# A change to a kernel

A Trainium2 kernel in Tile. Each change is traced through the code before it is run; then its result is given, and at the end why.

## The inputs

The reference program's inputs, by name, type and shape:

~~~text
x: float32 [2, 256, 64, 64]
L0_conv_w_qkv: float32 [768, 256]
L0_conv_w_proj: float32 [256, 256]
L1_conv_g_w: float32 [256, 256]
L1_conv_g_b: float32 [256]
L1_conv_theta_w: float32 [64, 64]
L1_conv_theta_b: float32 [64]
L1_conv_phi_w: float32 [64, 192]
L1_conv_phi_b: float32 [64]
L1_conv_W_w: float32 [256, 256]
L1_conv_W_b: float32 [256]
L1_conv_bn_gamma: float32 [256]
L1_conv_bn_beta: float32 [256]
L1_conv_bn_mean: float32 [256]
L1_conv_bn_var: float32 [256]
~~~

## The kernel

This version passes the check below.

~~~python
import math
from contextlib import ExitStack
import concourse.bass as bass
import concourse.tile as tile
from concourse import mybir
from concourse._compat import with_exitstack
from concourse.masks import make_identity
F32 = mybir.dt.float32
BF16 = mybir.dt.bfloat16
AF = mybir.ActivationFunctionType
ALU = mybir.AluOpType
AX = mybir.AxisListType
B, C, HH, WW = 2, 256, 64, 64
N = HH * WW
HEADS, D = 8, 32
QH = 4
QUADS = HEADS // QH
CM = C // 4
M = N // 4
P = 128
NC = C // P
NB = 512
NI = N // NB
NJ = N // P
EPS = 1e-5
G_B, W_B, GAMMA, BETA, MEAN, VAR, THETA_B, PHI_B = 0, 2, 4, 6, 8, 10, 12, 13
NPAR = 14
@with_exitstack
def conv_attention(
    ctx: ExitStack,
    tc: tile.TileContext,
    x: bass.AP,
    wqk: bass.AP,
    wv: bass.AP,
    wproj: bass.AP,
    gw: bass.AP,
    ww: bass.AP,
    thetaw: bass.AP,
    phiw: bass.AP,
    params: bass.AP,
    out: bass.AP,
):
    nc = tc.nc
    scale = 1.0 / math.sqrt(D)
    const = ctx.enter_context(tc.tile_pool(name="const", bufs=1))
    big = ctx.enter_context(tc.tile_pool(name="big", bufs=1))
    qkv = ctx.enter_context(tc.tile_pool(name="qkv", bufs=2))
    work = ctx.enter_context(tc.tile_pool(name="work", bufs=2))
    probs = ctx.enter_context(tc.tile_pool(name="probs", bufs=4))
    ps_s = ctx.enter_context(tc.tile_pool(name="ps_s", bufs=2, space=bass.MemoryType.PSUM))
    ps_m = ctx.enter_context(tc.tile_pool(name="ps_m", bufs=1, space=bass.MemoryType.PSUM))
    ps_a = ctx.enter_context(tc.tile_pool(name="ps_a", bufs=1, space=bass.MemoryType.PSUM))
    def scores(name):
        return ps_s.tile([P, 2, NB], F32, tag="s", name=name)
    def scratch(name):
        return ps_m.tile([P, 2, NB], F32, tag="m", name=name)
    def accumulator(which, name):
        return ps_a.tile([P, NB], F32, tag=which, name=name)
    wqk_sb = const.tile([P, NC, QUADS, 2, P], F32, name="wqk_sb")
    wv_sb = const.tile([P, NC, C], F32, name="wv_sb")
    wproj_sb = const.tile([P, NC, C], F32, name="wproj_sb")
    gw_sb = const.tile([P, NC, C], F32, name="gw_sb")
    ww_sb = const.tile([P, NC, C], F32, name="ww_sb")
    theta_w = const.tile([CM, 2 * CM], F32, name="theta_w")
    phi_w = const.tile([P, NC, 2 * CM], F32, name="phi_w")
    par = const.tile([P, NPAR], F32, name="par")
    def load_x(b):
        t = big.tile([P, NC, N], F32, tag="x", name=f"x{b}")
        src = x[b].rearrange("(o p) n -> p o n", p=P)
        for i in range(4):
            cols = bass.ts(i, N // 4)
            nc.sync.dma_start(out=t[:, :, cols], in_=src[:, :, cols])
        return t
    nc.scalar.dma_start(out=wqk_sb, in_=wqk.rearrange("(o p) a t m -> p o a t m", p=P))
    nc.scalar.dma_start(out=wv_sb, in_=wv.rearrange("(o p) m -> p o m", p=P))
    x_sb = load_x(0)
    nc.scalar.dma_start(out=wproj_sb, in_=wproj.rearrange("(o p) m -> p o m", p=P))
    nc.scalar.dma_start(out=gw_sb, in_=gw.rearrange("(o p) m -> p o m", p=P))
    nc.scalar.dma_start(out=ww_sb, in_=ww.rearrange("(o p) m -> p o m", p=P))
    nc.scalar.dma_start(out=theta_w, in_=thetaw)
    nc.scalar.dma_start(out=par, in_=params)
    nc.gpsimd.memset(phi_w[0:CM, 0, :], 0.0)
    nc.scalar.dma_start(out=phi_w[CM:P, 0, :], in_=phiw[0 : P - CM, :])
    nc.scalar.dma_start(out=phi_w[:, 1, :], in_=phiw[P - CM :, :])
    ident = const.tile([P, P], F32, name="ident")
    make_identity(nc, ident)
    ident_b = const.tile([P, P], BF16, name="ident_b")
    nc.vector.tensor_copy(ident_b, ident)
    ones = const.tile([P, P], F32, name="ones")
    nc.gpsimd.memset(ones, 1.0)
    ones_b = const.tile([P, P], BF16, name="ones_b")
    nc.vector.tensor_copy(ones_b, ones)
    bn_scale = const.tile([P, NC], F32, name="bn_scale")
    bn_shift = const.tile([P, NC], F32, name="bn_shift")
    nc.vector.tensor_scalar_add(bn_scale, par[:, VAR : VAR + NC], EPS)
    nc.scalar.activation(bn_scale, bn_scale, AF.Sqrt)
    nc.vector.reciprocal(bn_scale, bn_scale)
    nc.vector.tensor_mul(bn_scale, bn_scale, par[:, GAMMA : GAMMA + NC])
    nc.vector.tensor_sub(bn_shift, par[:, W_B : W_B + NC], par[:, MEAN : MEAN + NC])
    nc.vector.tensor_mul(bn_shift, bn_shift, bn_scale)
    nc.vector.tensor_add(bn_shift, bn_shift, par[:, BETA : BETA + NC])
    terms = {}
    for heads in (QH, 2):
        terms[heads] = [
            const.tile([P, NB // P, heads, P // heads], BF16, name=f"terms{heads}_{i}")
            for i in range(2)
        ]
        for t in terms[heads]:
            nc.gpsimd.memset(t, 0.0)
    def negated_rows(name, n, neg):
        t = terms[neg.shape[2]][n % 2]
        rest = work.tile([P, NB // P, QH], F32, tag="rest", name=f"rest_{name}")
        rest = rest[:, :, : neg.shape[2]]
        nc.vector.tensor_copy(t[:, :, :, 0], neg)
        nc.vector.tensor_sub(rest, neg, t[:, :, :, 0])
        nc.vector.tensor_copy(t[:, :, :, 1], rest)
        nc.vector.tensor_sub(rest, rest, t[:, :, :, 1])
        nc.vector.tensor_copy(t[:, :, :, 2], rest)
        pt = scratch(f"pt_{name}")
        for j in range(NB // P):
            nc.tensor.matmul(
                pt[:, 0, bass.ts(j, P)],
                t[:, j].rearrange("p h d -> p (h d)"),
                ident_b,
                start=True,
                stop=True,
            )
        rows = work.tile([P, NB], BF16, tag="rows", name=f"rows_{name}", bufs=3)
        nc.vector.tensor_copy(rows, pt[:, 0, :])
        return rows
    def prepare(b, qd, x_sb, done):
        n = f"{b}_{qd}"
        q = qkv.tile([P, N], F32, tag="q", name=f"q_{n}")
        k = qkv.tile([P, N], F32, tag="k", name=f"k_{n}")
        v = qkv.tile([P, NJ, QH, D], F32, tag="v", name=f"v_{n}")
        done[:] = [q, k, v]
        for i in range(NI):
            cols = bass.ts(i, NB)
            pq = scratch(f"pq_{n}_{i}")
            for t in range(2):
                for c in range(NC):
                    nc.tensor.matmul(
                        pq[:, t, :],
                        wqk_sb[:, c, qd, t, :],
                        x_sb[:, c, cols],
                        start=(c == 0),
                        stop=(c == NC - 1),
                    )
            nc.scalar.copy(q[:, cols], pq[:, 0, :])
            nc.vector.tensor_copy(k[:, cols], pq[:, 1, :])
            yield
        for g in range(NJ // 8):
            pv = scratch(f"pv_{n}_{g}")
            for j in range(8):
                for c in range(NC):
                    nc.tensor.matmul(
                        pv[:, j // 4, bass.ts(j % 4, P)],
                        x_sb[:, c, bass.ts(8 * g + j, P)],
                        wv_sb[:, c, bass.ts(qd, P)],
                        start=(c == 0),
                        stop=(c == NC - 1),
                    )
            nc.vector.tensor_copy(
                v[:, bass.ts(g, 8)].rearrange("p j h d -> p (j h d)"),
                pv.rearrange("p t m -> p (t m)"),
            )
            yield
    def maxima(b, qd, i, q, k, n, done):
        part = work.tile([P, NB // P, QH, NI], F32, tag="part", name=f"part_{b}_{qd}_{i}")
        for g in range(NB // P):
            for j in range(NI):
                for pair in (1, 0):
                    ps = scratch(f"ps_{b}_{qd}_{i}_{g}_{j}_{pair}")
                    for t in range(2):
                        rows = bass.ts(2 * pair + t, D)
                        nc.tensor.matmul(
                            ps[:, t, :],
                            q[rows, bass.ds(i * NB + g * P, P)],
                            k[rows, bass.ts(j, NB)],
                            start=True,
                            stop=True,
                        )
                    nc.vector.tensor_reduce(
                        part[:, g, bass.ts(pair, 2), j], ps, AX.X, ALU.max
                    )
                    yield
        neg = work.tile([P, NB // P, QH], F32, tag="neg", name=f"neg_{b}_{qd}_{i}")
        nc.vector.tensor_reduce(neg, part, AX.X, ALU.max, negate=True)
        done.append(negated_rows(f"{b}_{qd}_{i}", n, neg))
    def all_maxima(b, quads, done):
        for qd in range(QUADS):
            for i in range(NI):
                q, k, _ = quads[qd]
                yield from maxima(b, qd, i, q, k, qd * NI + i, done)
    def advance(steps, n=1):
        for _ in range(n):
            next(steps, None)
    def attend(b, qd, quads, rows, y, maxes, behind):
        q, k, v = quads[qd]
        waiting = None
        acc, den = [], []
        def score(s, pair, i, j):
            for t in range(2):
                h = 2 * pair + t
                nc.tensor.matmul(
                    s[:, t, :],
                    k[bass.ts(h, D), bass.ts(j, P)],
                    q[bass.ts(h, D), bass.ts(i, NB)],
                    start=True,
                    stop=False,
                )
        def subtract(s, pair, i):
            for t in range(2):
                h = 2 * pair + t
                nc.tensor.matmul(
                    s[:, t, :],
                    ones_b[bass.ts(h, D), :],
                    rows[qd * NI + i][bass.ts(h, D), :],
                    start=False,
                    stop=True,
                )
        def exponentials(s, pair, i, j):
            p = probs.tile([P, 2, NB], F32, tag="p", name=f"p_{b}_{qd}_{i}_{j}_{pair}")
            nc.scalar.activation(p, s, AF.Exp, scale=scale)
            return p
        def weigh(i, j, p):
            if j == 0:
                acc[:] = [accumulator("acc", f"acc_{b}_{qd}_{i}")]
            for h in range(QH):
                nc.tensor.matmul(
                    acc[0][bass.ts(h, D), :],
                    v[:, j, h, :],
                    p[h // 2][:, h % 2, :],
                    start=(j == 0),
                    stop=(j == NJ - 1),
                )
        def add(i, j, p):
            if j == 0:
                den[:] = [accumulator("den", f"den_{b}_{qd}_{i}")]
            for h in range(QH):
                nc.tensor.matmul(
                    den[0][bass.ts(h, D), :],
                    ones[:, :D],
                    p[h // 2][:, h % 2, :],
                    start=(j == 0),
                    stop=(j == NJ - 1),
                )
        def normalize(i):
            num = work.tile([P, NB], F32, tag="num", name=f"num_{b}_{qd}_{i}", bufs=1)
            r = work.tile([P, NB], F32, tag="r", name=f"r_{b}_{qd}_{i}", bufs=1)
            nc.vector.tensor_copy(num, acc[0])
            nc.scalar.copy(r, den[0])
            yield
            for c in range(8):
                cols = bass.ts(c, NB // 8)
                nc.vector.reciprocal(r[:, cols], r[:, cols])
                yield
            nc.gpsimd.tensor_mul(y[:, qd, bass.ts(i, NB)], num, r)
        normal = iter(())
        for i in range(NI):
            for j in range(NJ):
                s = scores(f"s_{b}_{qd}_{i}_{j}_0")
                score(s, 0, i, j)
                advance(maxes)
                subtract(s, 0, i)
                p = [exponentials(s, 0, i, j)]
                if waiting is not None:
                    weigh(*waiting)
                s = scores(f"s_{b}_{qd}_{i}_{j}_1")
                score(s, 1, i, j)
                advance(maxes)
                subtract(s, 1, i)
                p.append(exponentials(s, 1, i, j))
                if waiting is not None:
                    add(*waiting)
                    if waiting[1] == NJ - 1:
                        normal = normalize(waiting[0])
                waiting = (i, j, p)
                advance(normal)
                if j % 2 == 1:
                    advance(behind)
        weigh(*waiting)
        add(*waiting)
        for _ in normalize(NI - 1):
            pass
    def project(b, y, x_sb):
        for i in range(NI):
            cols = bass.ts(i, NB)
            s = scores(f"proj_{b}_{i}")
            for o in range(NC):
                for c in range(NC):
                    nc.tensor.matmul(
                        s[:, o, :],
                        wproj_sb[:, c, bass.ts(o, P)],
                        y[:, c, cols],
                        start=(c == 0),
                        stop=(c == NC - 1),
                    )
            nc.vector.tensor_add(y[:, :, cols], s, x_sb[:, :, cols])
    def pooled(ap):
        return ap.rearrange("p (r a w b) -> p r w a b", a=2, w=WW // 2, b=2)
    def non_local(b, y, pump):
        theta = qkv.tile([P, N], F32, tag="q", name=f"theta_{b}")
        kv = qkv.tile([P, M + NC * M], F32, tag="k", name=f"kv_{b}")
        phi = kv[:, :M]
        wg = kv[:, M:].rearrange("p (m o) -> p m o", o=C)
        g = qkv.tile([P, NC, M], F32, tag="v", name=f"g_{b}")
        for i in range(NI):
            cols, small = bass.ts(i, NB), bass.ts(i, NB // 4)
            s = scores(f"tp_{b}_{i}")
            nc.tensor.matmul(s[:, 0, :], theta_w, y[:CM, 0, cols], start=True, stop=True)
            for c in range(NC):
                nc.tensor.matmul(
                    s[:, 1, :], phi_w[:, c, :], y[:, c, cols], start=(c == 0), stop=(c == NC - 1)
                )
            nc.scalar.activation(
                theta[:, cols], s[:, 0, :], AF.Identity, bias=par[:, THETA_B : THETA_B + 1]
            )
            nc.vector.tensor_reduce(
                phi[:, small].rearrange("p (r w) -> p r w", w=WW // 2),
                pooled(s[:, 1, :]),
                AX.XY,
                ALU.max,
            )
            nc.vector.tensor_scalar_add(
                phi[:, small], phi[:, small], par[:, PHI_B : PHI_B + 1]
            )
            s = scores(f"g_{b}_{i}")
            for o in range(NC):
                for c in range(NC):
                    nc.tensor.matmul(
                        s[:, o, :],
                        gw_sb[:, c, bass.ts(o, P)],
                        y[:, c, cols],
                        start=(c == 0),
                        stop=(c == NC - 1),
                    )
                nc.vector.tensor_reduce(
                    g[:, o, small].rearrange("p (r w) -> p r w", w=WW // 2),
                    pooled(s[:, o, :]),
                    AX.XY,
                    ALU.max,
                )
                nc.vector.tensor_scalar_add(
                    g[:, o, small], g[:, o, small], par[:, G_B + o : G_B + o + 1]
                )
            pump(2)
        for t in range(M // P // 2):
            a = accumulator(("acc", "den")[t % 2], f"wg_{b}_{t}")
            for j in range(2):
                for c in range(NC):
                    nc.tensor.matmul(
                        a[:, bass.ts(j, C)],
                        g[:, c, bass.ts(2 * t + j, P)],
                        ww_sb[:, c, :],
                        start=(c == 0),
                        stop=(c == NC - 1),
                    )
            nc.scalar.copy(
                wg[:, bass.ts(t, 2), :].rearrange("p m o -> p (m o)"), a
            )
        negs = []
        for i in range(NI):
            neg = work.tile([P, NB // P, 2], F32, tag="neg1", name=f"neg1_{b}_{i}", bufs=NI)
            for g2 in range(NB // P // 2):
                pair = [scores(f"f_{b}_{i}_{g2}_{h}") for h in range(2)]
                for j in range(M // NB):
                    for h in range(2):
                        half = bass.ts(h, CM)
                        nc.tensor.matmul(
                            pair[h][:, j, :],
                            theta[half, bass.ds(i * NB + (2 * g2 + h) * P, P)],
                            phi[half, bass.ts(j, NB)],
                            start=True,
                            stop=True,
                        )
                for h in range(2):
                    nc.vector.tensor_reduce(
                        neg[:, 2 * g2 + h, 0:1], pair[h], AX.XY, ALU.max, negate=True
                    )
                pump(2)
            nc.vector.tensor_copy(neg[:, :, 1], neg[:, :, 0])
            negs.append(neg)
        dst = out[b].rearrange("(o p) n -> p o n", p=P)
        last = M // P // 2 - 1
        acc, waiting = {}, None
        def weigh(i, t, p):
            if t == 0:
                acc[i] = [accumulator(w, f"y_{b}_{i}_{w}") for w in ("acc", "den")]
                acc[i].append(p)
            else:
                total = probs.tile([P, 2, NB], F32, tag="p", name=f"sum_{b}_{i}_{t}")
                nc.gpsimd.tensor_add(total, acc[i][NC], p)
                acc[i][NC] = total
            for j in range(2):
                edge = dict(start=(t == 0 and j == 0), stop=(t == last and j == 1))
                for o in range(NC):
                    nc.tensor.matmul(
                        acc[i][o], wg[:, 2 * t + j, bass.ts(o, P)], p[:, j, :], **edge
                    )
            if t == last:
                finish.append(i)
        finish = []
        def result(i):
            cols = bass.ts(i, NB)
            den = scratch(f"den1_{b}_{i}")
            for j in range(2):
                nc.tensor.matmul(
                    den[:, 0, :], ones, acc[i][NC][:, j, :], start=(j == 0), stop=(j == 1)
                )
            r = work.tile([P, NB], F32, tag="r", name=f"r1_{b}_{i}", bufs=1)
            z = probs.tile([P, NC, NB], F32, tag="p", name=f"z_{b}_{i}")
            nc.vector.reciprocal(r, den[:, 0, :])
            for o in range(NC):
                nc.vector.scalar_tensor_tensor(
                    z[:, o, :], acc[i][o], bn_scale[:, o : o + 1], r, ALU.mult, ALU.mult
                )
                nc.vector.scalar_tensor_tensor(
                    z[:, o, :], z[:, o, :], bn_shift[:, o : o + 1], y[:, o, cols], ALU.add, ALU.add
                )
            nc.sync.dma_start(out=dst[:, :, cols], in_=z)
        later = negated_rows(f"l1_{b}_0", 0, negs[0])
        for i in range(NI):
            rows = later
            for t in range(last + 1):
                s = scores(f"f2_{b}_{i}_{t}")
                for h in range(2):
                    half = bass.ts(h, CM)
                    nc.tensor.matmul(
                        s[:, h, :],
                        phi[half, bass.ts(2 * t + h, P)],
                        theta[half, bass.ts(i, NB)],
                        start=True,
                        stop=False,
                    )
                for h in range(2):
                    half = bass.ts(h, CM)
                    nc.tensor.matmul(
                        s[:, h, :], ones_b[half, :], rows[half, :], start=False, stop=True
                    )
                p = probs.tile([P, 2, NB], F32, tag="p", name=f"p1_{b}_{i}_{t}")
                nc.scalar.activation(p, s, AF.Exp)
                if waiting is not None:
                    weigh(*waiting)
                waiting = (i, t, p)
                if finish:
                    result(finish.pop())
                if t == 1 and i + 1 < NI:
                    later = negated_rows(f"l1_{b}_{i + 1}", i + 1, negs[i + 1])
                pump(2)
        weigh(*waiting)
        result(finish.pop())
    class Quads(list):
        def __init__(self, b, x_sb):
            self.made = [[] for _ in range(QUADS)]
            self.steps = [prepare(b, qd, x_sb, self.made[qd]) for qd in range(QUADS)]
        def __getitem__(self, qd):
            for _ in self.steps[qd]:
                pass
            return self.made[qd]
    def begin(b, x_sb):
        quads, rows = Quads(b, x_sb), []
        return quads, rows, all_maxima(b, quads, rows)
    LEAD = 3
    PIECES = (NB // P) * NI * (QH // 2)
    now = begin(0, x_sb)
    advance(now[2], PIECES + 2 * LEAD)
    for b in range(B):
        y = big.tile([P, NC, N], F32, tag="y", name=f"y{b}")
        quads, rows, maxes = now
        for qd in range(QUADS):
            behind = quads.steps[qd + 1] if qd + 1 < QUADS else iter(())
            attend(b, qd, quads, rows, y, maxes, behind)
        project(b, y, x_sb)
        if b + 1 < B:
            x_sb = load_x(b + 1)
            now = begin(b + 1, x_sb)
            def warm(quads=now[0], maxes=now[2]):
                for _ in quads.steps[0]:
                    yield
                for _ in range(PIECES + 2 * LEAD):
                    advance(maxes)
                    yield
            w = warm()
            non_local(b, y, lambda n, w=w: advance(w, n))
            for _ in w:
                pass
        else:
            non_local(b, y, lambda n: None)
_OUT = (B, C, HH, WW)
def _layouts(i):
    import numpy as np
    def t(w):
        return np.ascontiguousarray(np.asarray(w).T)
    def channels(v):
        v = np.asarray(v)
        if v.shape[0] < P:
            v = np.tile(v, P // v.shape[0])
        return v.reshape(-1, P).T
    wt = t(i["L0_conv_w_qkv"])
    q, k = (wt[:, s * C : (s + 1) * C].reshape(C, QUADS, P) for s in range(2))
    names = ["g_b", "W_b", "bn_gamma", "bn_beta", "bn_mean", "bn_var", "theta_b", "phi_b"]
    return {
        "x": np.ascontiguousarray(i["x"]).reshape(B, C, N),
        "wqk": np.ascontiguousarray(np.stack([q, k], axis=2)),
        "wv": np.ascontiguousarray(wt[:, 2 * C :]),
        "wproj": t(i["L0_conv_w_proj"]),
        "gw": t(i["L1_conv_g_w"]),
        "ww": t(i["L1_conv_W_w"]),
        "thetaw": np.tile(t(i["L1_conv_theta_w"]), (1, 2)),
        "phiw": np.tile(t(i["L1_conv_phi_w"]), (1, 2)),
        "params": np.ascontiguousarray(
            np.concatenate([channels(i["L1_conv_" + n]) for n in names], axis=1)
        ),
    }
def kernel(**inputs):
    import concourse.bacc as bacc
    from concourse.bass_utils import run_bass_kernel_spmd
    nc = bacc.Bacc("TRN2", target_bir_lowering=False, num_devices=1)
    arrays, args = {}, []
    for name, a in _layouts(inputs).items():
        arrays[f"in_{name}_dram"] = a
        args.append(
            nc.dram_tensor(
                f"in_{name}_dram", a.shape, mybir.dt.from_np(a.dtype), kind="ExternalInput"
            ).ap()
        )
    args.append(nc.dram_tensor("out_0_dram", (B, C, N), F32, kind="ExternalOutput").ap())
    with tile.TileContext(nc) as tc:
        conv_attention(tc, *args)
    r = run_bass_kernel_spmd(nc, [arrays], core_ids=[0])
    return r.results[0]["out_0_dram"].reshape(_OUT)
~~~

## The check

Each version is built for the chip and then run in the instruction-level simulator with its race detector on. The run must end, and the outputs must be finite and agree with the reference within bounds. A version can fail by a data race, a semaphore race, a deadlock, NaN or inf, wrong values, a read of memory that it has not written, or a refusal by the build. The simulator fills memory that was never written with NaN and refuses most reads of bytes that still belong to an earlier tile. Tile gives a tile its slot at its first write; tiles of one tag take their slots in the order in which the code first writes them, while other ready work may be reordered; a deadlock over slots is found when the kernel is built.

## Change 1, to the kernel above

~~~diff
--- before.py
+++ after.py
@@ -44,18 +44,19 @@
     scale = 1.0 / math.sqrt(D)
     const = ctx.enter_context(tc.tile_pool(name="const", bufs=1))
     big = ctx.enter_context(tc.tile_pool(name="big", bufs=1))
+    xs = ctx.enter_context(tc.tile_pool(name="xs", bufs=2))
     qkv = ctx.enter_context(tc.tile_pool(name="qkv", bufs=2))
     work = ctx.enter_context(tc.tile_pool(name="work", bufs=2))
-    probs = ctx.enter_context(tc.tile_pool(name="probs", bufs=4))
+    probs = ctx.enter_context(tc.tile_pool(name="probs", bufs=6))
     ps_s = ctx.enter_context(tc.tile_pool(name="ps_s", bufs=2, space=bass.MemoryType.PSUM))
-    ps_m = ctx.enter_context(tc.tile_pool(name="ps_m", bufs=1, space=bass.MemoryType.PSUM))
+    ps_m = ctx.enter_context(tc.tile_pool(name="ps_m", bufs=3, space=bass.MemoryType.PSUM))
     ps_a = ctx.enter_context(tc.tile_pool(name="ps_a", bufs=1, space=bass.MemoryType.PSUM))
     def scores(name):
         return ps_s.tile([P, 2, NB], F32, tag="s", name=name)
     def scratch(name):
-        return ps_m.tile([P, 2, NB], F32, tag="m", name=name)
-    def accumulator(which, name):
-        return ps_a.tile([P, NB], F32, tag=which, name=name)
+        return ps_m.tile([P, NB], F32, tag="m", name=name)
+    def accumulator(name):
+        return ps_a.tile([P, NB], F32, tag="a", name=name)
     wqk_sb = const.tile([P, NC, QUADS, 2, P], F32, name="wqk_sb")
     wv_sb = const.tile([P, NC, C], F32, name="wv_sb")
     wproj_sb = const.tile([P, NC, C], F32, name="wproj_sb")
@@ -64,16 +65,14 @@
     theta_w = const.tile([CM, 2 * CM], F32, name="theta_w")
     phi_w = const.tile([P, NC, 2 * CM], F32, name="phi_w")
     par = const.tile([P, NPAR], F32, name="par")
-    def load_x(b):
-        t = big.tile([P, NC, N], F32, tag="x", name=f"x{b}")
-        src = x[b].rearrange("(o p) n -> p o n", p=P)
-        for i in range(4):
-            cols = bass.ts(i, N // 4)
-            nc.sync.dma_start(out=t[:, :, cols], in_=src[:, :, cols])
+    def load_x(b, i, name):
+        t = xs.tile([P, NC, NB], F32, tag="x", name=f"x_{name}_{b}_{i}")
+        nc.sync.dma_start(
+            out=t, in_=x[b].rearrange("(o p) n -> p o n", p=P)[:, :, bass.ts(i, NB)]
+        )
         return t
     nc.scalar.dma_start(out=wqk_sb, in_=wqk.rearrange("(o p) a t m -> p o a t m", p=P))
     nc.scalar.dma_start(out=wv_sb, in_=wv.rearrange("(o p) m -> p o m", p=P))
-    x_sb = load_x(0)
     nc.scalar.dma_start(out=wproj_sb, in_=wproj.rearrange("(o p) m -> p o m", p=P))
     nc.scalar.dma_start(out=gw_sb, in_=gw.rearrange("(o p) m -> p o m", p=P))
     nc.scalar.dma_start(out=ww_sb, in_=ww.rearrange("(o p) m -> p o m", p=P))
@@ -119,16 +118,16 @@
         pt = scratch(f"pt_{name}")
         for j in range(NB // P):
             nc.tensor.matmul(
-                pt[:, 0, bass.ts(j, P)],
+                pt[:, bass.ts(j, P)],
                 t[:, j].rearrange("p h d -> p (h d)"),
                 ident_b,
                 start=True,
                 stop=True,
             )
         rows = work.tile([P, NB], BF16, tag="rows", name=f"rows_{name}", bufs=3)
-        nc.vector.tensor_copy(rows, pt[:, 0, :])
+        nc.vector.tensor_copy(rows, pt)
         return rows
-    def prepare(b, qd, x_sb, done):
+    def prepare(b, qd, done):
         n = f"{b}_{qd}"
         q = qkv.tile([P, N], F32, tag="q", name=f"q_{n}")
         k = qkv.tile([P, N], F32, tag="k", name=f"k_{n}")
@@ -136,69 +135,66 @@
         done[:] = [q, k, v]
         for i in range(NI):
             cols = bass.ts(i, NB)
-            pq = scratch(f"pq_{n}_{i}")
-            for t in range(2):
+            xc = load_x(b, i, f"qkv{qd}")
+            for t, to in enumerate((q, k)):
+                pq = scratch(f"pq_{n}_{i}_{t}")
                 for c in range(NC):
                     nc.tensor.matmul(
-                        pq[:, t, :],
-                        wqk_sb[:, c, qd, t, :],
-                        x_sb[:, c, cols],
-                        start=(c == 0),
-                        stop=(c == NC - 1),
-                    )
-            nc.scalar.copy(q[:, cols], pq[:, 0, :])
-            nc.vector.tensor_copy(k[:, cols], pq[:, 1, :])
-            yield
-        for g in range(NJ // 8):
-            pv = scratch(f"pv_{n}_{g}")
-            for j in range(8):
+                        pq, wqk_sb[:, c, qd, t, :], xc[:, c, :], start=(c == 0), stop=(c == NC - 1)
+                    )
+                nc.scalar.copy(to[:, cols], pq)
+                yield
+            pv = scratch(f"pv_{n}_{i}")
+            for j in range(NB // P):
                 for c in range(NC):
                     nc.tensor.matmul(
-                        pv[:, j // 4, bass.ts(j % 4, P)],
-                        x_sb[:, c, bass.ts(8 * g + j, P)],
+                        pv[:, bass.ts(j, P)],
+                        xc[:, c, bass.ts(j, P)],
                         wv_sb[:, c, bass.ts(qd, P)],
                         start=(c == 0),
                         stop=(c == NC - 1),
                     )
-            nc.vector.tensor_copy(
-                v[:, bass.ts(g, 8)].rearrange("p j h d -> p (j h d)"),
-                pv.rearrange("p t m -> p (t m)"),
-            )
+            nc.scalar.copy(v[:, bass.ts(i, NB // P)].rearrange("p j h d -> p (j h d)"), pv)
             yield
     def maxima(b, qd, i, q, k, n, done):
         part = work.tile([P, NB // P, QH, NI], F32, tag="part", name=f"part_{b}_{qd}_{i}")
-        for g in range(NB // P):
-            for j in range(NI):
+        for j in range(NI):
+            for g in range(NB // P):
                 for pair in (1, 0):
-                    ps = scratch(f"ps_{b}_{qd}_{i}_{g}_{j}_{pair}")
-                    for t in range(2):
-                        rows = bass.ts(2 * pair + t, D)
+                    for h in (2 * pair, 2 * pair + 1):
+                        ps = scratch(f"ps_{b}_{qd}_{i}_{g}_{j}_{h}")
                         nc.tensor.matmul(
-                            ps[:, t, :],
-                            q[rows, bass.ds(i * NB + g * P, P)],
-                            k[rows, bass.ts(j, NB)],
+                            ps,
+                            q[bass.ts(h, D), bass.ds(i * NB + g * P, P)],
+                            k[bass.ts(h, D), bass.ts(j, NB)],
                             start=True,
                             stop=True,
                         )
-                    nc.vector.tensor_reduce(
-                        part[:, g, bass.ts(pair, 2), j], ps, AX.X, ALU.max
-                    )
+                        nc.vector.tensor_reduce(part[:, g, h, j : j + 1], ps, AX.X, ALU.max)
                     yield
         neg = work.tile([P, NB // P, QH], F32, tag="neg", name=f"neg_{b}_{qd}_{i}")
         nc.vector.tensor_reduce(neg, part, AX.X, ALU.max, negate=True)
         done.append(negated_rows(f"{b}_{qd}_{i}", n, neg))
-    def all_maxima(b, quads, done):
-        for qd in range(QUADS):
+    QUAD = [(b, qd) for b in range(B) for qd in range(QUADS)]
+    made = {w: [] for w in QUAD}
+    steps = {w: prepare(*w, made[w]) for w in QUAD}
+    rows = []
+    def all_maxima():
+        for w in QUAD:
+            if w != QUAD[0]:
+                for _ in steps[w]:
+                    pass
             for i in range(NI):
-                q, k, _ = quads[qd]
-                yield from maxima(b, qd, i, q, k, qd * NI + i, done)
+                yield from maxima(*w, i, *made[w][:2], len(rows), rows)
+    maxes = all_maxima()
     def advance(steps, n=1):
         for _ in range(n):
             next(steps, None)
-    def attend(b, qd, quads, rows, y, maxes, behind):
-        q, k, v = quads[qd]
+    def attend(b, qd, y, behind):
+        q, k, v = made[b, qd]
+        first = QUAD.index((b, qd)) * NI
         waiting = None
-        acc, den = [], []
+        acc, sums = [], {}
         def score(s, pair, i, j):
             for t in range(2):
                 h = 2 * pair + t
@@ -215,7 +211,7 @@
                 nc.tensor.matmul(
                     s[:, t, :],
                     ones_b[bass.ts(h, D), :],
-                    rows[qd * NI + i][bass.ts(h, D), :],
+                    rows[first + i][bass.ts(h, D), :],
                     start=False,
                     stop=True,
                 )
@@ -225,7 +221,7 @@
             return p
         def weigh(i, j, p):
             if j == 0:
-                acc[:] = [accumulator("acc", f"acc_{b}_{qd}_{i}")]
+                acc[:] = [accumulator(f"acc_{b}_{qd}_{i}")]
             for h in range(QH):
                 nc.tensor.matmul(
                     acc[0][bass.ts(h, D), :],
@@ -235,27 +231,45 @@
                     stop=(j == NJ - 1),
                 )
         def add(i, j, p):
-            if j == 0:
-                den[:] = [accumulator("den", f"den_{b}_{qd}_{i}")]
-            for h in range(QH):
-                nc.tensor.matmul(
-                    den[0][bass.ts(h, D), :],
-                    ones[:, :D],
-                    p[h // 2][:, h % 2, :],
-                    start=(j == 0),
-                    stop=(j == NJ - 1),
-                )
-        def normalize(i):
+            for pair in range(2):
+                who = nc.vector if pair == 1 and j % 4 else nc.gpsimd
+                key = (pair, who is nc.vector)
+                if key not in sums:
+                    sums[key] = p_first[key] = p[pair]
+                    continue
+                tag = f"sum{key[0]}{int(key[1])}"
+                have = sums[key]
+                if have is p_first[key]:
+                    sums[key] = work.tile(
+                        [P, 2, NB], F32, tag=tag, name=f"{tag}_{b}_{qd}_{i}", bufs=1
+                    )
+                who.tensor_add(sums[key], have, p[pair])
+        def normalize(i, parts):
             num = work.tile([P, NB], F32, tag="num", name=f"num_{b}_{qd}_{i}", bufs=1)
+            nc.scalar.copy(num, acc[0])
+            yield
+            yield
+            den = scratch(f"den_{b}_{qd}_{i}")
+            for n in range(2):
+                for h in range(QH):
+                    mine = [t for (pair, _), t in sorted(parts.items()) if pair == h // 2]
+                    if n < len(mine):
+                        nc.tensor.matmul(
+                            den[bass.ts(h, D), :],
+                            ones[:, :D],
+                            mine[n][:, h % 2, :],
+                            start=(n == 0),
+                            stop=(n == len(mine) - 1),
+                        )
             r = work.tile([P, NB], F32, tag="r", name=f"r_{b}_{qd}_{i}", bufs=1)
-            nc.vector.tensor_copy(num, acc[0])
-            nc.scalar.copy(r, den[0])
+            nc.scalar.copy(r, den)
             yield
             for c in range(8):
                 cols = bass.ts(c, NB // 8)
                 nc.vector.reciprocal(r[:, cols], r[:, cols])
                 yield
             nc.gpsimd.tensor_mul(y[:, qd, bass.ts(i, NB)], num, r)
+        p_first = {}
         normal = iter(())
         for i in range(NI):
             for j in range(NJ):
@@ -274,18 +288,21 @@
                 if waiting is not None:
                     add(*waiting)
                     if waiting[1] == NJ - 1:
-                        normal = normalize(waiting[0])
+                        normal = normalize(waiting[0], dict(sums))
+                        sums.clear()
+                        p_first.clear()
                 waiting = (i, j, p)
                 advance(normal)
-                if j % 2 == 1:
+                if j % 4 == 3:
                     advance(behind)
         weigh(*waiting)
         add(*waiting)
-        for _ in normalize(NI - 1):
+        for _ in normalize(NI - 1, dict(sums)):
             pass
-    def project(b, y, x_sb):
+    def project(b, y):
         for i in range(NI):
             cols = bass.ts(i, NB)
+            xc = load_x(b, i, "res")
             s = scores(f"proj_{b}_{i}")
             for o in range(NC):
                 for c in range(NC):
@@ -296,10 +313,10 @@
                         start=(c == 0),
                         stop=(c == NC - 1),
                     )
-            nc.vector.tensor_add(y[:, :, cols], s, x_sb[:, :, cols])
+            nc.vector.tensor_add(y[:, :, cols], s, xc)
     def pooled(ap):
         return ap.rearrange("p (r a w b) -> p r w a b", a=2, w=WW // 2, b=2)
-    def non_local(b, y, pump):
+    def non_local(b, y):
         theta = qkv.tile([P, N], F32, tag="q", name=f"theta_{b}")
         kv = qkv.tile([P, M + NC * M], F32, tag="k", name=f"kv_{b}")
         phi = kv[:, :M]
@@ -344,9 +361,8 @@
                 nc.vector.tensor_scalar_add(
                     g[:, o, small], g[:, o, small], par[:, G_B + o : G_B + o + 1]
                 )
-            pump(2)
         for t in range(M // P // 2):
-            a = accumulator(("acc", "den")[t % 2], f"wg_{b}_{t}")
+            a = scratch(f"wg_{b}_{t}")
             for j in range(2):
                 for c in range(NC):
                     nc.tensor.matmul(
@@ -378,15 +394,14 @@
                     nc.vector.tensor_reduce(
                         neg[:, 2 * g2 + h, 0:1], pair[h], AX.XY, ALU.max, negate=True
                     )
-                pump(2)
-            nc.vector.tensor_copy(neg[:, :, 1], neg[:, :, 0])
+                nc.vector.tensor_copy(neg[:, :, 1], neg[:, :, 0])
             negs.append(neg)
         dst = out[b].rearrange("(o p) n -> p o n", p=P)
         last = M // P // 2 - 1
         acc, waiting = {}, None
         def weigh(i, t, p):
             if t == 0:
-                acc[i] = [accumulator(w, f"y_{b}_{i}_{w}") for w in ("acc", "den")]
+                acc[i] = [accumulator(f"y_{b}_{i}_0"), scratch(f"y_{b}_{i}_1")]
                 acc[i].append(p)
             else:
                 total = probs.tile([P, 2, NB], F32, tag="p", name=f"sum_{b}_{i}_{t}")
@@ -406,11 +421,11 @@
             den = scratch(f"den1_{b}_{i}")
             for j in range(2):
                 nc.tensor.matmul(
-                    den[:, 0, :], ones, acc[i][NC][:, j, :], start=(j == 0), stop=(j == 1)
+                    den, ones, acc[i][NC][:, j, :], start=(j == 0), stop=(j == 1)
                 )
             r = work.tile([P, NB], F32, tag="r", name=f"r1_{b}_{i}", bufs=1)
             z = probs.tile([P, NC, NB], F32, tag="p", name=f"z_{b}_{i}")
-            nc.vector.reciprocal(r, den[:, 0, :])
+            nc.vector.reciprocal(r, den)
             for o in range(NC):
                 nc.vector.scalar_tensor_tensor(
                     z[:, o, :], acc[i][o], bn_scale[:, o : o + 1], r, ALU.mult, ALU.mult
@@ -447,46 +462,21 @@
                     result(finish.pop())
                 if t == 1 and i + 1 < NI:
                     later = negated_rows(f"l1_{b}_{i + 1}", i + 1, negs[i + 1])
-                pump(2)
-        weigh(*waiting)
+            weigh(*waiting)
         result(finish.pop())
-    class Quads(list):
-        def __init__(self, b, x_sb):
-            self.made = [[] for _ in range(QUADS)]
-            self.steps = [prepare(b, qd, x_sb, self.made[qd]) for qd in range(QUADS)]
-        def __getitem__(self, qd):
-            for _ in self.steps[qd]:
-                pass
-            return self.made[qd]
-    def begin(b, x_sb):
-        quads, rows = Quads(b, x_sb), []
-        return quads, rows, all_maxima(b, quads, rows)
     LEAD = 3
-    PIECES = (NB // P) * NI * (QH // 2)
-    now = begin(0, x_sb)
-    advance(now[2], PIECES + 2 * LEAD)
+    for i in range(NI):
+        for w in QUAD[:QUADS]:
+            advance(steps[w], 3)
+        advance(maxes, (NB // P) * (QH // 2))
+    advance(maxes, 2 * LEAD)
     for b in range(B):
         y = big.tile([P, NC, N], F32, tag="y", name=f"y{b}")
-        quads, rows, maxes = now
         for qd in range(QUADS):
-            behind = quads.steps[qd + 1] if qd + 1 < QUADS else iter(())
-            attend(b, qd, quads, rows, y, maxes, behind)
-        project(b, y, x_sb)
-        if b + 1 < B:
-            x_sb = load_x(b + 1)
-            now = begin(b + 1, x_sb)
-            def warm(quads=now[0], maxes=now[2]):
-                for _ in quads.steps[0]:
-                    yield
-                for _ in range(PIECES + 2 * LEAD):
-                    advance(maxes)
-                    yield
-            w = warm()
-            non_local(b, y, lambda n, w=w: advance(w, n))
-            for _ in w:
-                pass
-        else:
-            non_local(b, y, lambda n: None)
+            later = QUAD[QUAD.index((b, qd)) + 1 :]
+            attend(b, qd, y, steps[later[0]] if later else iter(()))
+        project(b, y)
+        non_local(b, y)
 _OUT = (B, C, HH, WW)
 def _layouts(i):
     import numpy as np
~~~

### Trace

1. Hunks in order.
- Pools: `xs` (bufs 2) is new, `probs` goes 4 to 6, `ps_m` goes to 3 slots of one bank, and `accumulator` has the single tag `a` with one slot.
- `load_x` loads one 512-column chunk into tag `x`.
- `negated_rows` and `prepare` use one-bank scratch. `prepare` yields three times per chunk.
- `maxima` swaps its loops to j, g and reduces one head at a time.
- `QUAD`, `made`, `steps`, `rows` and `all_maxima` span both batches.
- `attend` sums probabilities on GpSimd and VectorE into tags `sum00`, `sum10`, `sum11`. `normalize` does the den matmuls.
- `project` reloads x.
- `non_local` drops `pump`. The `neg` column copy moves to 16 spaces of indent. The accumulators become tag `a` plus a scratch. `weigh(*waiting)` moves from 8 to 12 spaces.
- The driver warms both quads chunk by chunk.

2. PSUM space. `s` takes 2 x 2 banks, `m` takes 3 x 1 and `a` takes 1, which is 8 banks, the whole of PSUM. It fits.

3. SBUF per partition, in bytes. const is 4096 + 4 x 2048 + 512 + 1024 + 56 + 1536 (identities and ones) + 16 + 4096 (terms) = 19528. y is 32768, xs 8192, qkv 2 x 49152 = 98304, probs 24576. work is 128 + 1024 + 128 + 3072 + 2048 + 2048 + 256 + 12288 = 20992. The total is 204360. The Trainium skill's SBUF page leaves about 208 KiB, 212992 bytes. About 8 KiB remains.

4. Does the warm-up write k and q before `maxima` reads them? Each trip runs `advance(steps[w], 3)` for both quads, which is one full chunk (q, k, v), then `advance(maxes, 8)`. `maxima` for i = 0 at j = 0 needs q columns 0..511 and k chunk 0, both written. The eight yields cover g = 0..3 and two pairs. Trip 7 uses k chunk 7, just written. 64 yields finish i = 0, and six more append `rows[0]` and start i = 1. `rows[n]` is appended at pull 64(n+1)+1, while `attend` has pulled at least 70 + 64n when it first uses `rows[n]` for n > 0. For n = 1 that is 134 against 129. The lead holds.

5. Quad turnover. `q_1_0` is the third `q` tile and takes the slot of `q_0_0`, whose last reader is attend(0,0). `theta_0` takes that of `q_0_1`, then `q_1_1` that of `theta_0`, then `theta_1` that of `q_1_0`. Each earlier holder is finished in code order. attend(0,1) gives `behind` 64 advances, above the 24 needed. `rows[16]` stays alive through non_local(0), which needs two more `rows` tiles; three slots serve.

6. Do the sum tiles deadlock? After (i, 31) is added, `normal` advances at j = 0 (copy of num), at j = 1 (second yield), and emits the den matmuls at j = 2. Before that advance, `add(i+1, 1)` makes the new `sum00`, with one slot still held by the old one. The new write waits for the den matmuls, and these need only the old sums and a scratch slot. The six `p` tiles of j = 0..2 fit in six slots, so PE reaches the den matmuls. No cycle forms. The keys are (0,False), (1,False), (1,True): one part for heads 0 and 1, two for heads 2 and 3. The flags `start=(n == 0)`, `stop=(n == len(mine) - 1)` match. Each head is one quadrant of the bank, and the PSUM page of the Trainium skill gives zero regions per bank and quadrant. GpSimd operands here are all SBUF.

7. The `neg` copy in `non_local`: which bytes exist when it runs? The tile is `[P, 4, 2]`, tag `neg1`, eight slots. In `for g2 in range(NB // P // 2)`, g2 takes 0 and 1. At g2 = 0 the reductions write `neg[:, 0, 0]` and `neg[:, 1, 0]`. Then, now inside that loop, `nc.vector.tensor_copy(neg[:, :, 1], neg[:, :, 0])` reads four values: groups 0, 1, 2 and 3. Groups 2 and 3 are written only at g2 = 1.

8. Can anything else have put bytes there? For b = 0 each i has its own slot of the eight, and nothing memsets the tile. So on b = 0, i = 0, g2 = 0 the copy reads two words per partition that no instruction has written. VectorE program order does not bring the later reductions forward: those write what this copy reads, so Tile keeps them behind it. At g2 = 1 the copy runs again with all four groups present and repairs column 1, so the NaN does not flow into `negated_rows`. The bad read itself remains on every schedule, eight times in the first batch.

9. `weigh(*waiting)` at 12 spaces. `last` = 1024/128/2 - 1 = 3. For i = 0: t = 1, 2, 3 weigh (0,0), (0,1), (0,2), and `waiting` is (0,3,p). After the t loop the moved line weighs (0,3), so `finish` = [0]. Nothing resets `waiting`. At i = 1, t = 0, `weigh(*waiting)` weighs (0,3) again: the sum tile gains p twice, on a chip both accumulators gain the last 256 keys twice, and `finish` = [0, 0]. There `result(0)` runs with the last quarter counted double. The pattern repeats for i = 0..6; only i = 7 is counted once. On a chip these values would be finite and wrong.

10. Does the second entry in `finish` lock slots? At i = 1, t = 1, `weigh(1,0)` wants tag `a`, held by `acc[0][0]` until the second `result(0)` reads it. That `result` needs a den scratch, which follows `acc[1][1]` in tag `m`. The matmul into `acc[1][1]` does not depend on the one into `acc[1][0]`, so it can go first; `m` then holds `acc[0][1]`, `acc[1][1]` and den, three slots. A schedule exists, though a scheduler that holds PE to code order would stop here. A deadlock is possible and not forced.

11. Other places. `wg` in scratch runs its two column groups one after the other in a bank, each closed before the next starts. `project` takes its chunk from `load_x(b, i, "res")`, written before its read. Both close.

12. Weighing. The partial `neg` read is certain on every schedule and comes in the first trip of the first non_local, ahead of any weighing. Behind it stands the double weighing, wrong values on a chip, and a possible slot deadlock. The forecast is a failure, first seen as a read of never-written `neg` entries.

Verdict before the run: it reads memory that it has not written, or goes out of bounds (chance of passing: 2 in 100).

### Result

The version read memory that it had not written, or went out of bounds.

~~~text
RuntimeError: Attempt to read data for sbuf tensor neg1_0_0_18250 (id: 1242) accessed memory that's partially uninitialized
~~~

## Trying a fix

Steps 7 and 8 found it: `neg1_0_0` in the message is the `neg` tile of b = 0, i = 0, and "partially uninitialized" fits groups 2 and 3. The copy must follow the g2 loop. Step 9's `weigh(*waiting)` is the same indentation slip and moves back too.

~~~diff
--- before.py
+++ after.py
@@ -395,5 +395,5 @@
                         neg[:, 2 * g2 + h, 0:1], pair[h], AX.XY, ALU.max, negate=True
                     )
-                nc.vector.tensor_copy(neg[:, :, 1], neg[:, :, 0])
+            nc.vector.tensor_copy(neg[:, :, 1], neg[:, :, 0])
             negs.append(neg)
         dst = out[b].rearrange("(o p) n -> p o n", p=P)
@@ -463,5 +463,5 @@
                 if t == 1 and i + 1 < NI:
                     later = negated_rows(f"l1_{b}_{i + 1}", i + 1, negs[i + 1])
-            weigh(*waiting)
+        weigh(*waiting)
         result(finish.pop())
     LEAD = 3
~~~

After both trips of g2 all four groups of column 0 exist, so the copy reads only written words. With the weighing after the i loop each (i, t) is weighed once, and `result(0)` comes before `weigh(1, 0)` wants tag `a`. Tag `m` then holds at most `acc[0][1]`, den and `acc[1][1]`. No space is added. The remaining risk is a hidden slot deadlock around the sums or the six `p` slots; step 6 found none, so a pass is likely. Chance of passing: 88 in 100.

The patched version passed the check.

The pass confirms both hunks together; neither was run alone, and the patched version was not run on a chip. The patch cures both faults and adds no ordering beyond the data's own. It gives up only the copy's place inside the g2 loop; a copy of the two groups just reduced could stay there. The forecast's list for tag `m` omits `pt`, which uses the same three slots.

## Why change 1 failed

The deciding rule is the check's own: most reads must cover only bytes that some instruction has written to the tile being read. Before the change the copy stood behind the g2 loop, which protected it. The second rule is that a pending item is weighed once; before the change `weigh(*waiting)` stood behind the loop over i.

By the code, the early read alone would leave a chip's result intact: the copy at g2 = 1 rewrites column 1 from four finished groups before `negated_rows` uses it. The doubled weighing would give wrong values there.

The trace in hindsight. The forecast reached the real cause. Steps 7 and 8 decided it, and both hold. The result also settles the possible slot deadlock of step 10 for the failing version: such a deadlock is found when the kernel is built, and that version reached the simulator. The doubled `weigh(0,3)` of step 9 follows from the code, since `waiting` is not reset, but no run shows it by itself. The patched version has neither fault, and its pass answers the doubts about space, lead and sum slots in steps 3 to 6 for the simulator.

To carry over. When a change moves a whole-tile statement into or out of a loop that fills the tile piece by piece, list which pieces are written on the first trip and compare them with what the statement reads. For a pending item flushed after a loop, check that it is cleared or flushed once.
